# A change to a kernel

A Trainium2 kernel in raw Bass. Each change is traced through the code before it is run; then its result is given, and at the end why.

## The inputs

From the reference program:

~~~python
kernel_name = 'mk_hybrid_d1_jaxref_r4_18c4ee'
~~~

The reference program's inputs, by name, type and shape:

~~~text
L0_attn_a_x: float32 [16, 512, 256]
L0_attn_a_Wq: float32 [256, 256]
L0_attn_a_Wk: float32 [256, 256]
L0_attn_a_Wv: float32 [256, 256]
L0_attn_a_Wo: float32 [256, 256]
L0_attn_b_Wq: float32 [256, 256]
L0_attn_b_bq: float32 [256]
L0_attn_b_Wk: float32 [256, 256]
L0_attn_b_bk: float32 [256]
L0_attn_b_Wv: float32 [256, 256]
L0_attn_b_bv: float32 [256]
L0_attn_b_Wf: float32 [16, 256]
L0_attn_b_bf: float32 [16]
L0_attn_b_Wo: float32 [256, 256]
L0_attn_b_bo: float32 [256]
L0_ffn_router_w: float32 [64, 256]
L0_ffn_w_gate: float32 [64, 256, 192]
L0_ffn_w_up: float32 [64, 256, 192]
L0_ffn_w_down: float32 [64, 192, 256]
L0_ffn_ws_gate_up: float32 [256, 384]
L0_ffn_ws_down: float32 [192, 256]
~~~

## The kernel

This version passes the check below. Parts that the changes do not touch are left out, as marked.

~~~python
import numpy as np
def wait(eng, sem, value):
    if not isinstance(value, int) or value > 0:
        eng.wait_ge(sem, value)
def passed_by(eng, passed):
    eng.sem_inc(passed, 1)
def walk(eng, total, trip, look_back, stages):
    deepest = max(lag for lag, _ in stages)
    lead = trip * -(-(deepest + look_back) // trip)
    def step(s, k, peeled):
        for lag, stage in stages:
            if not peeled or 0 <= s - lag < total:
                stage(s - lag, (k - lag) % trip)
    for s in range(lead):
        step(s, s % trip, True)
    with eng.Fori(lead // trip, total // trip) as i:
# ... lines 17 to 22 left out
def attention_project(nc, dram, x_in, wq, wk, wv, const, ahead):
    import concourse.bass as bass
# ... lines 25 to 28 left out
    P, D, H, DK = 128, 256, 16, 16
    TPB, TRIP = 4, 8
    S = TPB * P
    SEQS = 16
    TILES = SEQS * TPB
    HALF = DK // 2
    with ExitStack() as ctx:
        def sb(name, shape, dt=fp32):
            return ctx.enter_context(nc.sbuf_tensor("a1_" + name, shape, dt))
# ... lines 38 to 77 left out
        def _(sp):
# ... lines 79 to 83 left out
            def load(n, k):
                j, u = k % TPB, k % 2
                wait(sp, xn_done, n - TRIP + 1)
                sp.dma_start(xt[:, k, :], x_in[bass.ds(n * P, P), :]).then_inc(x_loaded[k], 16)
            def store_v(n, k):
                if k % TPB == TPB - 1:
                    sp.wait_ge(v_copied, n + 1)
                    first = (n - TPB + 1) * P
                    sp.dma_start(dram["v"][bass.ds(first, S), :].rearrange("(t p) d -> p t d", p=P), v[:, k // TPB]).then_inc(v_stored[k // TPB], 16)
# ... lines 93 to 104 left out
        def _(pool):
# ... lines 106 to 108 left out
            def inverse_deviation(n, k):
                j, u = k % TPB, k % 2
                pool.wait_ge(mv_done, n + 1)
                nc.gpsimd.tensor_tensor(var_eps[:, u], mean_var[:, j, 1:2], eps[:], ALU.add).then_inc(ve_done, 1)
# ... lines 113 to 119 left out
            def rotated(n, k):
# ... lines 121 to 123 left out
                nc.gpsimd.tensor_tensor(qk[:, u, :], rot_cos[:, u, :], rot_sin[:, u, :], ALU.add).then_inc(qk_done, 1)
# ... lines 125 to 206 left out
                j, u = k % TPB, k % 2
                pe.wait_ge(xn_done, n + 1)
                wait(pe, xnT_done, n)
                for c in range(2):
                    last = nc.tensor.transpose(ps_x[:, c, :], xn[:, j, c * P:(c + 1) * P], ident[:])
                last.then_inc(x_turned, 1)
            def project(n, k):
                j, u = k % TPB, k % 2
                pe.wait_ge(xnT_done, n + 1)
                wait(pe, rot_done, n - 1)
                for c in range(2):
                    last = nc.tensor.matmul(ps_qk[u][:], xnT[:, u, c, :], w_qk[:, c, :], start=c == 0, stop=c == 1)
                last.then_inc(qk_projected, 1)
                wait(pe, v_copied, n - 1)
                for c in range(2):
                    last = nc.tensor.matmul(ps_v[u][:], xnT[:, u, c, :], w_v[:, c, :], start=c == 0, stop=c == 1)
                last.then_inc(v_projected, 1)
            def turn_qk(n, k):
                j, u = k % TPB, k % 2
                pe.wait_ge(qk_done, n + 1)
                wait(pe, rest_done, n - 1)
                for g in range(4):
                    last = nc.tensor.transpose(ps_t[u][:, g, :], qk[:, u, g * P:(g + 1) * P], ident[:])
                last.then_inc(qk_turned, 1)
            walk(pe, TILES, TRIP, TRIP, [(2, turn_x), (3, project), (5, turn_qk)])
def attention_mix(nc, dram, x_in, x_out, const):
    import concourse.bass as bass
    from concourse import mybir
    from contextlib import ExitStack
    fp32, bf16 = mybir.dt.float32, mybir.dt.bfloat16
    ALU, ACT, AX = mybir.AluOpType, mybir.ActivationFunctionType, mybir.AxisListType
    P, D, H, DK, S = 128, 256, 16, 16, 512
    SEQS, QT = 16, S // P
    PAIRS = H // 2
    PERIOD = 2 * PAIRS
    TOTAL = SEQS * PAIRS
    HALF = H // 2
    VW = 2 * DK
    Q_PARTS = (0, 0, 1, 1, 0, 2)
    K_PARTS = (0, 1, 0, 1, 2, 0)
    MAX_SLOTS = 3
    ROW = ((0, 16, 32, 48, 64, 80), (64, 80, 96, 0, 16, 32))
    SHIFT_ROW = (96, 48)
    K_ALL = (98, 112)
    L_TURN, L_S, L_MIX, L_OCOPY, L_OTURN = 1, 6, 8, 9, 10
    L_ATT, L_OUT, L_STORE = (10, 12), (11, 13), 14
    def turns_in_order(order, total):
        at, n = {}, 0
        for s in range(total):
            for name, lag, every, phase in order:
                if 0 <= s - lag < TOTAL and (s - lag) % every == phase:
                    at[name, s] = n
                    n += 1
        return at
    M_RING, S_RING = 2, 3
    M_ORDER = [("max0", 0, 1, 0), ("max1", 0, 1, 0), ("shift", L_TURN, 4, 3), ("output", L_OTURN, 2, 1), ("max2", 0, 1, 0), ("max3", 0, 1, 0),
               ("out0", L_OUT[0], PAIRS, PAIRS - 1), ("out1", L_OUT[1], PAIRS, PAIRS - 1)]
    S_ORDER = [(f"score{i}", L_S, 1, 0) for i in range(8)] + [(f"att{q}", L_ATT[q], PAIRS, PAIRS - 1) for q in range(2)]
    M_AT, S_AT = turns_in_order(M_ORDER, TOTAL + 16), turns_in_order(S_ORDER, TOTAL + 16)
    M_PERIOD, S_PERIOD = 2 * (4 * PAIRS + 2 + PAIRS // 2 + 2), 2 * (8 * PAIRS + 2)
    with ExitStack() as ctx:
        def sb(name, shape, dt=fp32):
            return ctx.enter_context(nc.sbuf_tensor("a2_" + name, shape, dt))
        def pb(name, shape, dt=fp32):
            return ctx.enter_context(nc.psum_tensor("a2_" + name, shape, dt))
        def sem(name):
            return nc.alloc_semaphore("a2_" + name)
        woT = sb("woT", [P, 2, D])
        ident, wo_rows = const["ident_sb"], const["wo_rows"]
        qs = [sb(f"qs{u}", [P, H, S], bf16) for u in range(2)]
        ks = [sb(f"ks{u}", [P, H, S], bf16) for u in range(2)]
        vs = sb("vs", [P, QT, D])
        va = [sb(f"va{u}", [P, QT, H * VW]) for u in range(2)]
        xr = [sb(f"xr{u}", [P, QT, D]) for u in range(2)]
        row_max = sb("row_max", [P, 2, QT, 2, 4])
        high = sb("high", [P, QT, 2, 4], bf16)
        high_low = sb("high_low", [P, QT, 2, 2, 4])
        m_parts = sb("m_parts", [2 * HALF, 2, S], bf16)
        probs = sb("probs", [P, 2, 4, QT, S])
        o_sb = sb("o_sb", [P, 2, S])
# ... lines 287 to 293 stand in the diff
        w_turned, w_copied = sem("w_turned"), sem("w_copied")
        rows_set = [sem(f"rows_set{u}") for u in range(2)]
        va_zeroed, va_ones = sem("va_zeroed"), sem("va_ones")
        first_loaded = [[sem(f"first_loaded{u}{f}") for f in range(2)] for u in range(2)]
        rest_loaded = [[sem(f"rest_loaded{u}{f}") for f in range(2)] for u in range(2)]
        v_loaded, va_done, pool_passed = sem("v_loaded"), sem("va_done"), sem("pool_passed")
        xr_loaded = [sem(f"xr_loaded{u}") for u in range(2)]
        m_loaded = [sem(f"m_loaded{f}") for f in range(2)]
        m_filled, m_drained, s_filled, s_drained = sem("m_filled"), sem("m_drained"), sem("s_filled"), sem("s_drained")
        high_set, high_wide, low_set = sem("high_set"), sem("high_wide"), sem("low_set")
        pv_done, o_copied, rden_done = sem("pv_done"), sem("o_copied"), sem("rden_done")
        stored = [sem(f"stored{q}") for q in range(2)]
        block = ctx.enter_context(nc.Block())
        class Pair:
            def __init__(self, base, k):
                self.base, self.k = base, k
                self.p, self.u = k % PAIRS, k // PAIRS % 2
            def count(self, per_pair, extra):
                return self.base * PERIOD * per_pair + self.k * per_pair + extra
            def ahead(self, pairs):
                return Pair(self.base, self.k + pairs)
        def turn_of(table, per_period, name, step):
            if isinstance(step.base, int):
                return table.get((name, PERIOD * step.base + step.k), -1)
            first = table[name, PERIOD + step.k]
            assert table[name, TOTAL - 2 * PERIOD + step.k] - first == (TOTAL // PERIOD - 3) * per_period
            return step.base * per_period + (first - per_period)
        def m_turn(name, step):
            return turn_of(M_AT, M_PERIOD, name, step)
        def s_turn(name, step):
            return turn_of(S_AT, S_PERIOD, name, step)
        def m_bank(name, step):
            s = step.k if not isinstance(step.base, int) else PERIOD * step.base + step.k
            return ps_m[M_AT[name, s if isinstance(step.base, int) else PERIOD + s] % M_RING]
        def s_bank(name, step):
            s = step.k if not isinstance(step.base, int) else PERIOD * step.base + step.k
            return ps_s[S_AT[name, s if isinstance(step.base, int) else PERIOD + s] % S_RING]
        def walk_pairs(eng, stages):
            deepest = max(lag for lag, _ in stages)
            def step(base, k, peeled):
                for lag, stage in stages:
                    if peeled and not 0 <= PERIOD * base + k - lag < TOTAL:
                        continue
                    stage(Pair(base, k - lag), Pair(base, k))
            for k in range(PERIOD):
                step(0, k, True)
            with eng.Fori(1, TOTAL // PERIOD) as base:
                for k in range(PERIOD):
                    step(base, k, False)
            for k in range(deepest):
                step(TOTAL // PERIOD, k, True)
        @block.sync
        def _(sp):
            def load_qk(b, u, f, slots, loaded):
                for tiles, parts_of, half in ((qs, Q_PARTS, 0), (ks, K_PARTS, 2)):
                    for slot in slots:
                        src = dram["parts"][b, 4 * parts_of[slot] + half + f].rearrange("(g e d) t -> e d g t", e=2, d=DK)
                        for e in range(2):
                            row = ROW[e][slot]
                            sp.dma_start(tiles[u][row:row + DK, f * HALF + e:(f + 1) * HALF:2, :], src[e]).then_inc(loaded[u][f], 16)
            def scores_read(seq, f):
                wait(sp, s_filled, s_turn("score7", seq.ahead(4 * f + 3 + L_S)) + 1)
            def load_m(seq, u, f):
                wait(sp, m_drained, m_turn("shift", seq.ahead(4 * f + 3 + L_TURN)) + 1)
                for e in range(2):
                    for r in range(2):
                        row, at = SHIFT_ROW[e] + r, e * HALF + r * 4
                        sp.dma_start(qs[u][row:row + 1, f * HALF + e:(f + 1) * HALF:2, :], m_parts[at:at + 4, f, :]).then_inc(m_loaded[f], 16)
            def sequence(seq, b, u, last):
                before = seq.ahead(-PAIRS)
                if not last:
                    scores_read(before, 0)
                    load_qk(b + 1, 1 - u, 0, range(MAX_SLOTS), first_loaded)
                    if isinstance(b, int) and b == 0:
                        sp.wait_ge(rows_set[1], 3)
                    load_qk(b + 1, 1 - u, 0, range(MAX_SLOTS, len(Q_PARTS)), rest_loaded)
                load_m(seq, u, 0)
                wait(sp, va_done, b)
                sp.dma_start(vs[:], x_rows(dram["v"], b)).then_inc(v_loaded, 16)
                if not last:
                    scores_read(before, 1)
                    load_qk(b + 1, 1 - u, 1, range(MAX_SLOTS), first_loaded)
# ... lines 376 to 381 stand in the diff
            for f in range(2):
                load_qk(0, 0, f, range(MAX_SLOTS), first_loaded)
            sp.wait_ge(rows_set[0], 3)
            for f in range(2):
                load_qk(0, 0, f, range(MAX_SLOTS, len(Q_PARTS)), rest_loaded)
            for b in range(4):
                sequence(Pair(b // 2, b % 2 * PAIRS), b, b % 2, False)
            with sp.Fori(2, SEQS // 2 - 1) as i:
                for u in range(2):
                    sequence(Pair(i, u * PAIRS), 2 * i + u, u, False)
            for b in (SEQS - 2, SEQS - 1):
                sequence(Pair(b // 2, b % 2 * PAIRS), b, b % 2, b == SEQS - 1)
        @block.gpsimd
        def _(pool):
            def heads_of(u):
                return va[u][:].rearrange("p t (h w) -> p t h w", w=VW)
            for u in range(2):
                nc.gpsimd.memset(ks[u][32:64, 1::2, :], -1.0).then_inc(rows_set[u], 1)
                nc.gpsimd.memset(qs[u][32:64, 1::2, :], 0.0).then_inc(rows_set[u], 1)
                nc.gpsimd.memset(ks[u][96:98, 0::2, :], -1.0).then_inc(rows_set[u], 1)
                pool.wait_ge(rows_set[u], 3)
            for u in range(2):
                nc.gpsimd.memset(va[u][:], 0.0).then_inc(va_zeroed, 1)
            pool.wait_ge(va_zeroed, 2)
            for u in range(2):
                nc.gpsimd.memset(heads_of(u)[:, :, :, DK:DK + 1], 1.0).then_inc(va_ones, 1)
            pool.wait_ge(va_ones, 2)
            def split(n, step):
                if n.k % 4 != 3:
                    return
                group = n.k // 4
                pool.wait_ge(m_drained, m_turn("max3", n) + 1)
                passed_by(pool, pool_passed)
                nc.gpsimd.tensor_copy(high[:], row_max[:, group % 2]).then_inc(high_set, 1)
                pool.wait_ge(high_set, quarter(n))
                passed_by(pool, pool_passed)
                nc.gpsimd.tensor_copy(high_low[:, :, :, 0, :], high[:]).then_inc(high_wide, 1)
                pool.wait_ge(high_wide, quarter(n))
                nc.gpsimd.tensor_tensor(high_low[:, :, :, 1, :], row_max[:, group % 2], high_low[:, :, :, 0, :], ALU.subtract).then_inc(low_set, 1)
            def spread(n, step):
                if n.p != 0:
                    return
                pool.wait_ge(v_loaded, eighth(n, 16))
                wait(pool, pv_done, n.count(2, -2 * PAIRS))
                passed_by(pool, pool_passed)
                for t in range(QT):
                    last = nc.gpsimd.tensor_copy(heads_of(n.u)[:, t, :, 0:DK], vs[:, t, :].rearrange("p (h d) -> p h d", d=DK))
                last.then_inc(va_done, 1)
            def quarter(n):
                return n.base * (PERIOD // 4) + n.k // 4 + 1
            def eighth(n, per):
                return n.base * (PERIOD // PAIRS * per) + (n.k // PAIRS + 1) * per
            def store(q):
                def stage(n, step):
                    if n.p != PAIRS - 1:
# ... lines 437 to 443 stand in the diff
                pool.wait_ge(stored[q], 16 * SEQS)
        @block.tensor
        def _(pe):
            for i in range(2):
                wait(pe, w_copied, i)
                for c in range(2):
                    last = nc.tensor.transpose(ps_m[0][:, 0, c * P:(c + 1) * P], wo_rows[:, i, c * P:(c + 1) * P], ident[:])
                last.then_inc(w_turned, 1)
            pe.wait_ge(w_copied, 2)
            def max_products(t):
                def stage(n, step):
                    u = n.u
                    if n.p % 4 == 0 and t == 0:
                        pe.wait_ge(first_loaded[u][n.p // 4], 16 * 4 * MAX_SLOTS * (n.base + 1))
                    name = f"max{t}"
                    wait(pe, m_drained, m_turn(name, step) + 1 - M_RING)
                    for e in range(2):
                        rows = slice(ROW[e][0], ROW[e][0] + MAX_SLOTS * DK)
                        last = nc.tensor.matmul(m_bank(name, step)[:, e, :], qs[u][rows, 2 * n.p + e, t * P:(t + 1) * P], ks[u][rows, 2 * n.p + e, :],
                                                start=True, stop=True)
                    last.then_inc(m_filled, 1)
                return stage
            def turn_shift(n, step):
                if n.p % 4 != 3:
                    return
                pe.wait_ge(low_set, n.base * (PERIOD // 4) + n.k // 4 + 1)
                wait(pe, m_drained, m_turn("shift", step) + 1 - M_RING)
                bank = m_bank("shift", step)
                for t in range(QT):
                    last = nc.tensor.transpose(bank[0:2 * HALF, 0, t * P:(t + 1) * P], high_low[:, t].rearrange("p e r g -> p (e r g)"), ident[:])
                last.then_inc(m_filled, 1)
            def scores(i):
                def stage(n, step):
                    u, e, t = n.u, i // QT, i % QT
                    if n.p % 4 == 0 and i == 0:
                        f = n.p // 4
                        pe.wait_ge(rest_loaded[u][f], 16 * 4 * (len(Q_PARTS) - MAX_SLOTS) * (n.base + n.k // PERIOD + 1))
                        pe.wait_ge(rows_set[u], 3)
                        pe.wait_ge(m_loaded[f], n.base * 128 + n.k // PAIRS * 64 + 64)
                    name = f"score{i}"
                    wait(pe, s_drained, s_turn(name, step) + 1 - S_RING)
                    h = 2 * n.p + e
                    nc.tensor.matmul(s_bank(name, step)[:], ks[u][0:K_ALL[e], h, t * P:(t + 1) * P], qs[u][0:K_ALL[e], h, :],
                                     start=True, stop=True).then_inc(s_filled, 1)
                return stage
            def mix_values(second):
                def stage(n, step):
                    t = 2 * (n.k % 2) + second
                    group = n.k // 2
                    if t == 0:
                        pe.wait_ge(s_drained, s_turn("score7", n.ahead(1 + L_S)) + 1)
                        wait(pe, o_copied, n.base * (PERIOD // 2) + group)
                        if n.p == 0:
                            pe.wait_ge(va_done, n.base * 2 + n.k // PAIRS + 1)
                    h0 = 4 * (n.p // 2)
                    for j in range(4):
                        last = nc.tensor.matmul(ps_o[VW * j:VW * (j + 1), :], va[n.u][:, t, (h0 + j) * VW:(h0 + j + 1) * VW],
                                                probs[:, group % 2, j, t, :], start=t == 0, stop=t == QT - 1)
                    last.then_inc(pv_done, 1)
                return stage
            def turn_output(n, step):
                if n.p % 2 != 1:
                    return
                group = n.k // 2
                pe.wait_ge(o_copied, n.base * (PERIOD // 2) + group + 1)
                wait(pe, m_drained, m_turn("output", step) + 1 - M_RING)
                bank = m_bank("output", step)
                for t in range(QT):
                    last = nc.tensor.transpose(bank[:, 0, t * P:(t + 1) * P], o_sb[:, group % 2, t * P:(t + 1) * P], ident[:])
                last.then_inc(m_filled, 1)
            def turn_att(q):
                def stage(n, step):
                    if n.p != PAIRS - 1:
                        return
                    pe.wait_ge(m_drained, m_turn("output", n.ahead(L_OTURN)) + 1)
                    wait(pe, s_drained, s_turn(f"att{q}", step) + 1 - S_RING)
                    bank = s_bank(f"att{q}", step)
                    for t in range(2):
                        for c in range(2):
                            at = (2 * t + c) * P
                            last = nc.tensor.transpose(bank[:, at:at + P], att[:, n.u, 2 * q + t, c * P:(c + 1) * P], ident[:])
                    last.then_inc(s_filled, 1)
                return stage
            def project(q):
                def stage(n, step):
                    if n.p != PAIRS - 1:
                        return
                    pe.wait_ge(s_drained, s_turn(f"att{q}", n.ahead(L_ATT[q])) + 1)
                    wait(pe, m_drained, m_turn(f"out{q}", step) + 1 - M_RING)
                    bank = m_bank(f"out{q}", step)
                    for t in range(2):
                        for c in range(2):
                            last = nc.tensor.matmul(bank[:, 0, t * D:(t + 1) * D], attT[:, q, 2 * t + c, :], woT[:, c, :], start=c == 0, stop=c == 1)
                    last.then_inc(m_filled, 1)
                return stage
            walk_pairs(pe, [(0, max_products(0)), (L_S, scores(0)), (L_S, scores(1)), (L_MIX + 1, mix_values(1)),
                            (0, max_products(1)), (L_S, scores(2)), (L_S, scores(3)), (L_TURN, turn_shift), (L_OTURN, turn_output),
                            (0, max_products(2)), (L_S, scores(4)), (L_S, scores(5)), (L_MIX, mix_values(0)),
                            (0, max_products(3)), (L_S, scores(6)), (L_S, scores(7)),
                            (L_ATT[0], turn_att(0)), (L_ATT[1], turn_att(1)), (L_OUT[0], project(0)), (L_OUT[1], project(1))])
        @block.vector
        def _(dve):
            for i in range(2):
                dve.wait_ge(w_turned, i + 1)
                for c in range(2):
                    last = nc.vector.tensor_copy(woT[:, c, i * P:(i + 1) * P], ps_m[0][:, 0, c * P:(c + 1) * P])
                last.then_inc(w_copied, 1)
            def maxima(t):
                def stage(n, step):
                    name = f"max{t}"
                    dve.wait_ge(m_filled, m_turn(name, step) + 1)
                    nc.vector.tensor_reduce(row_max[:, n.k // 4 % 2, t, :, n.p % 4], m_bank(name, step)[:], AX.X, ALU.max).then_inc(m_drained, 1)
                return stage
            def copy_shift(n, step):
                if n.p % 4 != 3:
                    return
                f = n.p // 4
                dve.wait_ge(m_filled, m_turn("shift", step) + 1)
                wait(dve, m_loaded[f], n.base * 128 + n.k // PAIRS * 64)
                nc.vector.tensor_copy(m_parts[:, f, :], m_bank("shift", step)[0:2 * HALF, 0, :]).then_inc(m_drained, 1)
            def normalise(n, step):
                if n.p % 2 != 1:
                    return
                group = n.k // 2
                dve.wait_ge(m_filled, m_turn("output", step) + 1)
                heads = m_bank("output", step)[:, 0, :].rearrange("p (t j w) -> p t j w", t=QT, w=VW)
                nc.vector.reciprocal(rden[:, group % 2], heads[:, :, :, DK]).then_inc(rden_done, 1)
                dve.wait_ge(rden_done, n.base * (PERIOD // 2) + group + 1)
                h0 = 4 * (n.p // 2)
                dst = att[:, n.u, :, h0 * DK:(h0 + 4) * DK].rearrange("p t (j d) -> p t j d", d=DK)
                over = rden[:, group % 2].rearrange("p t (j o) -> p t j o", o=1).to_broadcast([P, QT, 4, DK])
                nc.vector.tensor_tensor(dst, heads[:, :, :, 0:DK], over, ALU.mult).then_inc(m_drained, 1)
            def residual(q):
                def stage(n, step):
                    if n.p != PAIRS - 1:
                        return
# ... lines 580 to 588 stand in the diff
        @block.scalar
        def _(act):
            def exponentials(i):
                def stage(n, step):
                    group, j, t = n.k // 2, 2 * (n.k % 2) + i // QT, i % QT
                    if j == 0:
                        wait(act, pv_done, n.count(2, t + 1 - 2 * QT))
                    name = f"score{i}"
                    act.wait_ge(s_filled, s_turn(name, step) + 1)
                    nc.scalar.activation(probs[:, group % 2, j, t, :], s_bank(name, step)[:], ACT.Exp, scale=DK ** -0.5).then_inc(s_drained, 1)
                return stage
            def copy_output(n, step):
                if n.p % 2 != 1:
                    return
                group = n.k // 2
                act.wait_ge(pv_done, n.count(2, 2))
                wait(act, m_filled, m_turn("output", n.ahead(L_OTURN - 4)) + 1)
                nc.scalar.activation(o_sb[:, group % 2, :], ps_o[:], ACT.Copy).then_inc(o_copied, 1)
            def copy_att(q):
                def stage(n, step):
                    if n.p != PAIRS - 1:
                        return
                    act.wait_ge(s_filled, s_turn(f"att{q}", step) + 1)
                    nc.scalar.activation(attT[:, q], s_bank(f"att{q}", step)[:].rearrange("p (a b) -> p a b", b=P), ACT.Copy).then_inc(s_drained, 1)
                return stage
            walk_pairs(act, [(L_S, exponentials(0)), (L_S, exponentials(1)), (L_OCOPY, copy_output)]
                       + [(L_S, exponentials(i)) for i in range(2, 8)] + [(L_ATT[0], copy_att(0)), (L_ATT[1], copy_att(1))])
def moe_front(nc, tag, dram, x_in, x_out, const):
    from concourse import mybir
    from contextlib import ExitStack
    fp32, bf16 = mybir.dt.float32, mybir.dt.bfloat16
    ALU, ACT, AX = mybir.AluOpType, mybir.ActivationFunctionType, mybir.AxisListType
    P, D, T, E, SF, CAP = 128, 256, 8192, 64, 192, 128
    SR = SF - P
    TILES, TPR = T // P, 4
    ROUNDS, S = TILES // TPR, TPR * P
    XB, RB, HELD = 3, 4, 4
    XT = 10
    MARK = -1e30
    GROUP = 4
    GROUPS = E // GROUP
    slots, slots_f = const["slots"], const["slots_f"]
    L_NORM, L_LOGITS, L_GATE = 1, 2, 3
    EARLY = ROUNDS // 2
    COUNTED = ROUNDS + L_GATE
    ASSIGN = [COUNTED + k // 2 for k in range(GROUPS)]
    def shared_at(r):
        return 2 * r + 2 if r < EARLY else r + EARLY + 2
    STEPS = shared_at(ROUNDS - 1) + 3
    with ExitStack() as ctx:
        def sb(name, shape, dt=fp32):
            return ctx.enter_context(nc.sbuf_tensor(f"{tag}f_" + name, shape, dt))
        def pb(name, shape, dt=fp32):
            return ctx.enter_context(nc.psum_tensor(f"{tag}f_" + name, shape, dt))
        def sem(name):
            return nc.alloc_semaphore(f"{tag}f_" + name)
        w_gu, w_d = const["ws_gate_up_sb"], const["ws_down_sb"]
        ident, rw_rows, spare_row = const["ident_sb"], const["rw_rows"], const["spare_row_sb"]
        rwT = sb("rwT", [P, 2, E])
        minus_half = sb("minus_half", [P, 1])
        eps = sb("eps", [P, 1])
        zeros = sb("zeros", [P, D + E])
        along = sb("along", [P, P])
        up_to = sb("up_to", [P, P], bf16)
        past = sb("past", [P, P], bf16)
        ones = sb("ones", [E, 1], bf16)
        later_tiles = sb("later_tiles", [P, 2 * E], bf16)
        x = sb("x", [P, XB, TPR, D])
        stats = sb("stats", [P, 2, TPR, 6])
        mean_var = sb("mean_var", [P, 2, TPR, 2])
        var_eps = sb("var_eps", [P, 2, TPR, 1])
        rstd = sb("rstd", [P, 2, TPR, 1])
        row = sb("row", [P, RB, TPR, D + E])
        x_turned = sb("x_turned", [P, 2, XT * S])
        top8 = sb("top8", [P, 2, TPR, 8])
        marked = sb("marked", [P, 2, TPR, E])
        logit = sb("logit", [P, 2, TPR, E])
        expd = sb("expd", [P, 2, TPR, E])
        picked = sb("picked", [P, 2, TPR, E])
        total = sb("total", [P, 2, TPR, 1])
        chosen = sb("chosen", [P, E, 1 + TILES], bf16)
        reached = sb("reached", [E, E, CAP], bf16)
        rise = sb("rise", [E, 2, GROUP, P], bf16)
# ... lines 672 to 677 left out
        xr = sb("xr", [P, 2, TPR, D])
        xo = sb("xo", [P, 2, TPR, D])
# ... lines 680 to 688 left out
        stored = [sem(f"stored{k}") for k in range(2)]
# ... lines 690 to 701 left out
        def in_turn(stages):
            for s in range(STEPS):
                for at, stage, items in stages:
# ... lines 705 to 708 left out
        def _(sp):
# ... lines 710 to 712 left out
            def load_residual(r):
                wait(sp, stored[r % 2], 16 * (r // 2))
                sp.dma_start(xr[:, r % 2], rounds_of(x_in, r)).then_inc(xr_loaded[r % 2], 16)
            def store_rows(s):
                sp.wait_ge(gate_done, s + 1)
                sp.dma_start(rounds_of(dram["rows"], s), row[:, s % RB]).then_inc(row_stored[s % RB], 16)
            def store(r):
                sp.wait_ge(added, 2 * (r + 1))
                sp.dma_start(rounds_of(x_out, r), xo[:, r % 2]).then_inc(stored[r % 2], 16)
# ... lines 722 to 735 left out
            for k in range(2):
                sp.wait_ge(stored[k], 16 * ROUNDS // 2)
        @block.gpsimd
        def _(pool):
# ... lines 740 to 751 left out
            def inverse_deviation(s):
                pool.wait_ge(mv_done, TPR * (s + 1))
                nc.gpsimd.tensor_tensor(var_eps[:, s % 2], mean_var[:, s % 2, :, 1:2], eps[:].rearrange("p (t o) -> p t o", o=1).to_broadcast([P, TPR, 1]),
                                        ALU.add).then_inc(ve_done, 1)
# ... lines 756 to 759 left out
            def gates(s):
                pool.wait_ge(recip_done, s + 1)
                wait(pool, row_stored[s % RB], 16 * (s // RB))
                nc.gpsimd.tensor_tensor(row[:, s % RB, :, D:], picked[:, s % 2], total[:, s % 2].to_broadcast([P, TPR, E]), ALU.mult).then_inc(gate_done, 1)
            def add(r):
                pool.wait_ge(xr_loaded[r % 2], 16 * (r // 2 + 1))
                for q in range(2):
                    half = xo[:, r % 2, 2 * q:2 * q + 2, :]
                    pool.wait_ge(down_copied, 2 * r + q + 1)
                    nc.gpsimd.tensor_tensor(half, half, xr[:, r % 2, 2 * q:2 * q + 2, :], ALU.add).then_inc(added, 1)
            in_turn([(lambda i: i, inverse_deviation, ROUNDS), (lambda i: i + L_GATE, gates, ROUNDS), (lambda r: shared_at(r) + 1, add, ROUNDS)])
        @block.vector
        def _(dve):
# ... lines 773 to 789 left out
            def normalise(s):
# ... lines 791 to 793 left out
                for t in range(TPR):
                    nc.vector.tensor_scalar(row[:, s % RB, t, 0:D], x[:, s % XB, t, :], mean_var[:, s % 2, t, 0:1], rstd[:, s % 2, t],
# ... lines 796 to 811 left out
            def pick(s):
# ... lines 813 to 816 left out
                nc.vector.tensor_reduce(total[:, s % 2], picked[:, s % 2], AX.X, ALU.add).then_inc(total_done, 1)
# ... lines 818 to 831 left out
            def count_below(k):
                dve.wait_ge(place_ready, k + 1)
                for j in range(GROUP):
                    e = GROUP * k + j
                    wait(dve, below_done, e - 1)
                    nc.vector.tensor_scalar(below[:, e % 2, :], (ps_l, ps_c)[k % 2][:, j * P:(j + 1) * P], spare_row[:], None, ALU.is_le, ALU.add,
# ... lines 838 to 846 left out
            nc.vector.scalar_tensor_tensor(number[:], ps_x[:, 0, 0:E], float(P), count[:], ALU.mult, ALU.add).then_inc(number_done, 1)
# ... lines 848 to 850 left out
            for out in (slots, slots_f):
                nc.vector.scalar_tensor_tensor(out[:], number[:], float(-P), empty[:], ALU.add, ALU.add).then_inc(slots_done, 1)
            dve.wait_ge(slots_done, 2)
        @block.scalar
        def _(act):
# ... lines 856 to 872 left out
            def copy_down(r):
                wait(act, stored[r % 2], 16 * (r // 2))
                for q in range(2):
                    act.wait_ge(down_done, 2 * r + q + 1)
                    nc.scalar.activation(xo[:, r % 2, 2 * q:2 * q + 2, :], ps_d[q][:], ACT.Copy).then_inc(down_copied, 1)
# ... lines 878 to 884 left out
        def _(pe):
# ... lines 886 to 891 left out
            def turn_x(q):
                def stage(s):
                    pe.wait_ge(xn_done, TPR * s + 2 * q + 2)
                    wait(pe, x_kept, 2 * s + q)
                    for t in range(2):
                        for c in range(2):
                            last = nc.tensor.transpose(ps_x[:, c, t * P:(t + 1) * P], row[:, s % RB, 2 * q + t, c * P:(c + 1) * P], ident[:])
# ... lines 899 to 970 left out
def moe_experts(nc, tag, dram, x_out, const):
    import concourse.bass as bass
# ... lines 973 to 976 left out
    P, D, T, E, F = 128, 256, 8192, 64, 192
    PAIRS, C = E // 2, 2
# ... lines 979 to 982 left out
    L_SAME, L_TURN, L_GU, L_TURN_H, L_DOWN, L_SCATTER = 2, 3, 4, 5, 6, 7
    with ExitStack() as ctx:
        def sb(name, shape, dt=fp32):
            return ctx.enter_context(nc.sbuf_tensor(f"{tag}e_" + name, shape, dt))
# ... lines 987 to 995 left out
        repeated = sb("repeated", [P, PAIRS])
        slots_1 = sb("slots_1", [P, PAIRS], u32)
# ... lines 998 to 1015 left out
        def in_turn(stages):
            for s in range(PAIRS + max(lag for lag, _ in stages)):
                for lag, stage in stages:
                    if 0 <= s - lag < PAIRS:
                        stage(s - lag)
        @block.sync
        def _(sp):
            for i in range(WB, PAIRS):
# ... lines 1024 to 1029 left out
        def _(pool):
            def gather(i):
                k = i % XB
                wait(pool, h_done, 2 * (i - XB + 1))
                for j in range(2):
                    pool.indirect_dma_start(xg[:, k, j, :], None, dram["rows"][:, :],
                                            bass.IndirectOffsetOnAxis(slots[:, 2 * i + j:2 * i + j + 1], 0)).then_inc(gathered[k], 16)
            def scatter(i):
# ... lines 1038 to 1041 left out
                for j, index in ((1, slots_1[:, i:i + 1]), (0, slots[:, 2 * i:2 * i + 1])):
                    pool.indirect_dma_start(x_out[:, :], bass.IndirectOffsetOnAxis(index, 0), y[:, i % YB, j, :], None,
                                            compute_op=ALU.add).then_inc(scattered, 16)
            in_turn([(L_SCATTER, scatter), (0, gather)])
            pool.wait_ge(scattered, 32 * PAIRS)
# ... lines 1047 to 1111 left out
        def _(dve):
            nc.vector.tensor_scalar(last_rows[:], spare_row[:], float(T), None, ALU.add).then_inc(rows_done, 1)
            dve.wait_ge(rows_done, 1)
            nc.vector.tensor_scalar(aside[:], slots_f[:], -1.0, last_rows[:], ALU.mult, ALU.add).then_inc(aside_done, 1)
            dve.wait_ge(aside_done, 1)
            def compare(i):
                dve.wait_ge(spread_0, i + 1)
                wait(dve, y0_ready, i - DB + 1)
                nc.vector.tensor_scalar(same[:, i % DB, :], ps_r[:], slots_f[:, 2 * i + 1:2 * i + 2], None, ALU.is_equal, ALU.add,
                                        accum_out=repeated[:, i:i + 1]).then_inc(same_done, 1)
            def set_aside(i):
                dve.wait_ge(same_done, i + 1)
                nc.vector.scalar_tensor_tensor(slots_1[:, i:i + 1], aside[:, 2 * i + 1:2 * i + 2], repeated[:, i:i + 1], slots_f[:, 2 * i + 1:2 * i + 2],
                                               ALU.mult, ALU.add).then_inc(slots_1_done, 1)
# ... lines 1126 to 1138 left out
def forget_attention(nc, x_in, x_out, const):
    import concourse.bass as bass
# ... lines 1141 to 1144 left out
    P, D, H, DK, B = 128, 256, 16, 16, 8
# ... lines 1146 to 1154 left out
    L_NORM, L_TURN, L_VF, L_LOGS, L_FEED, L_PHI, L_UPTO, L_EXPAND, L_S, L_PV, L_OUT, L_ADD = 1, 2, 3, 4, 6, 7, 8, 10, 11, 12, 13, 14
    def place(h):
        return h % 8 // PAIR * 4 + h // 8 * PAIR + h % PAIR
    with ExitStack() as ctx:
        def sb(name, shape, dt=fp32):
            return ctx.enter_context(nc.sbuf_tensor("b_" + name, shape, dt))
# ... lines 1161 to 1212 left out
        xo = sb("xo", [P, B, D])
# ... lines 1214 to 1220 left out
        stored = [sem(f"stored{k}") for k in range(B)]
# ... lines 1222 to 1229 left out
        def group_rows(t, n):
            return t.rearrange("(s c) d -> s c d", s=STEPS)[:, bass.ds(n * COLS, COLS), :]
        def in_turn(stages):
            for s in range(GROUPS + max(lag for lag, _ in stages)):
                for lag, stage in stages:
# ... lines 1235 to 1237 left out
        def _(sp):
# ... lines 1239 to 1241 left out
            def store(n):
                sp.wait_ge(added, n + 1)
                sp.dma_start(group_rows(x_out, n), xo[:, n % B, :]).then_inc(stored[n % B], 16)
            in_turn([(0, load), (HOLD - 1, store)])
            for k in range(B):
                sp.wait_ge(stored[k], 16 * GROUPS // B)
        @block.gpsimd
        def _(pool):
# ... lines 1250 to 1254 left out
            def inverse_deviation(n):
                pool.wait_ge(mv_done, n + 1)
                nc.gpsimd.tensor_tensor(var_eps[:, n % 2], mean_var[:, n % 4, 1:2], eps[:], ALU.add).then_inc(ve_done, 1)
# ... lines 1258 to 1278 left out
        def _(dve):
            nc.vector.tensor_reduce(odd_even[:], head_rows[:].rearrange("p (i j) -> p j i", j=PAIR), AX.X, ALU.add).then_inc(masks_done, 1)
            nc.vector.tensor_reduce(den_row[:], ident[:, DK:P:VW], AX.X, ALU.add).then_inc(masks_done, 1)
            nc.vector.tensor_reduce(first_row[:], ident[:, 0:32 * TERMS:32], AX.X, ALU.add).then_inc(masks_done, 1)
            nc.vector.tensor_scalar(minus_b[:], b_qk[:], -1.0, None, ALU.mult).then_inc(masks_done, 1)
            nc.vector.tensor_scalar(plus_one[:], b_qk[:], 1.0, None, ALU.add).then_inc(masks_done, 1)
# ... lines 1285 to 1290 left out
            nc.vector.tensor_scalar(no_exp[:], odd_even[:], -NO_EXP, NO_EXP, ALU.mult, ALU.add).then_inc(masks_done, 1)
            nc.vector.tensor_scalar(far[:], odd_even[:], -FAR, FAR, ALU.mult, ALU.add).then_inc(masks_done, 1)
# ... lines 1293 to 1295 left out
            for half in range(HALVES):
                nc.vector.tensor_scalar(q_plus_one[:, half, :], far[:], plus_one[:, half:half + 1], None, ALU.add).then_inc(masks_done, 1)
# ... lines 1298 to 1339 left out
            def features(n):
# ... lines 1341 to 1344 left out
                if blk < HALVES:
                    for j in range(PAIR):
                        last = nc.vector.scalar_tensor_tensor(q_bd[:, sg % 2, half, :, j, :], ps_p[:].rearrange("p (g t) -> p g t", t=P),
                                                              q_plus_one[:, half, j:j + 1], e_qk[:, n % 2, j, :].rearrange("p (g t) -> p g t", t=P),
                                                              ALU.add, ALU.max)
                else:
                    last = nc.vector.scalar_tensor_tensor(kT[:, sg % 2, half, :], ps_p[:], plus_one[:, blk:blk + 1], e_qk[:, n % 2, 0, :], ALU.add, ALU.max)
# ... lines 1352 to 1370 left out
            def add(n):
                dve.wait_ge(out_ready, n + 1)
                wait(dve, stored[n % B], 16 * (n // B))
                nc.vector.tensor_tensor(xo[:, n % B, :], ps_w[:].rearrange("p i a -> p (i a)")[:, D:2 * D], xt[:, n % HOLD, :], ALU.add).then_inc(added, 1)
            in_turn([(L_ADD, add), (0, statistics), (0, aggregate), (L_PHI, features), (L_S, weigh(0)), (L_S, weigh(1)), (L_S, weigh(2)),
                     (L_OUT, invert), (L_OUT, divide), (L_S, weigh(3)), (L_NORM, normalise), (L_VF, negative_gates), (L_LOGS, gate_logs)])
        @block.scalar
        def _(act):
# ... lines 1379 to 1423 left out
            in_turn([(L_VF, evacuate_values), (L_PV, copy_output), (L_TURN, evacuate_x), (L_LOGS, gate_exponentials), (L_OUT, copy_att),
                     (L_UPTO, decays), (L_FEED, exponentials)])
        @block.tensor
        def _(pe):
# ... lines 1428 to 1504 left out
            in_turn([(L_VF, project_values), (L_S, scores), (L_PV, mix_values), (L_TURN, turn_x), (L_OUT, turn_output), (L_FEED, project_features),
                     (L_OUT, turn_att), (L_UPTO, sum_logs), (L_OUT, project_out)])
def held_constants(nc, ctx, a):
    from concourse import mybir
    fp32 = mybir.dt.float32
    P, D, E, SF, STEPS = 128, 256, 64, 192, 16
# ... lines 1511 to 1546 left out
def program(nc, a):
# ... lines 1548 to 1550 left out
    P, D, T, E, SEQS, S = 128, 256, 8192, 64, 16, 512
# ... lines 1552 to 1559 left out
    def mixture(tag, x_in, x_out):
        with (nc.sbuf_tensor(tag + "_slots", [P, E], u32) as slots, nc.sbuf_tensor(tag + "_slots_f", [P, E], fp32) as slots_f,
              nc.sbuf_tensor(tag + "_w_gu", [P, PAIRS_HELD, 2, 2, 2, F], fp32) as w_gu, nc.sbuf_tensor(tag + "_w_d", [F // 2, PAIRS_HELD, 2, 2, D], fp32) as w_d):
            const = dict(held, slots=slots, slots_f=slots_f, w_gu=w_gu, w_d=w_d, w_gate=a["L0_ffn_w_gate"], w_up=a["L0_ffn_w_up"], w_down=a["L0_ffn_w_down"])
            with nc.cleanup_on_exit():
                moe_front(nc, tag, routed, x_in, x_out, const)
            with nc.cleanup_on_exit():
                moe_experts(nc, tag, routed, x_out, const)
# ... lines 1568 to 1581 left out
    P, S, DK, T = 128, 512, 16, 8192
# ... lines 1583 to 1587 left out
    step, col = p // 8, p % 8
# ... lines 1589 to 1617 left out
~~~

## The check

Each version is built for the chip and then run in the instruction-level simulator with its race detector on. The run must end, and the outputs must be finite and agree with the reference within bounds. A version can fail by a data race, a semaphore race, a deadlock, NaN or inf, wrong values, a read of memory that it has not written, or a refusal by the build. The simulator fills memory that was never written with NaN and refuses most reads of bytes that still belong to an earlier tile.

## Change 1, to the kernel above

~~~diff
--- before.py
+++ after.py
@@ -287,7 +287,7 @@
         rden = sb("rden", [P, 2, QT, 4])
         att = sb("att", [P, 2, QT, D])
         attT = sb("attT", [P, 2, 4, P])
-        xo = sb("xo", [P, 2, 2, D])
+        xo = sb("xo", [P, 2, 2, 2, D])
         ps_m = [pb(f"ps_m{u}", [P, 2, S]) for u in range(M_RING)]
         ps_s = [pb(f"ps_s{u}", [P, S]) for u in range(S_RING)]
         ps_o = pb("ps_o", [P, S])
@@ -376,6 +376,8 @@
                     load_qk(b + 1, 1 - u, 1, range(MAX_SLOTS, len(Q_PARTS)), rest_loaded)
                 load_m(seq, u, 1)
                 wait(sp, m_drained, m_turn("out1", before.ahead(-1 + L_OUT[1])) + 1)
+                for q in range(2):
+                    wait(sp, stored[q], 16 * (b - 1))
                 sp.dma_start(xr[u][:], x_rows(x_in, b)).then_inc(xr_loaded[u], 16)
             def x_rows(t, b):
                 return t[bass.ds(b * S, S), :].rearrange("(t p) d -> p t d", p=P)
@@ -437,7 +439,7 @@
                         return
                     pool.wait_ge(m_drained, m_turn(f"out{q}", n.ahead(L_OUT[q])) + 1)
                     row = n.base * (2 * S) + (n.k // PAIRS) * S + q * 2 * P
-                    pool.dma_start(x_out[bass.ds(row, 2 * P), :].rearrange("(t p) d -> p t d", p=P), xo[:, q]).then_inc(stored[q], 16)
+                    pool.dma_start(x_out[bass.ds(row, 2 * P), :].rearrange("(t p) d -> p t d", p=P), xo[:, n.u, q]).then_inc(stored[q], 16)
                 return stage
             walk_pairs(pool, [(L_TURN, split), (L_S, spread), (L_OUT[0] + 1, store(0)), (L_OUT[1] + 1, store(1))])
             for q in range(2):
@@ -580,9 +582,8 @@
                     dve.wait_ge(m_filled, m_turn(f"out{q}", step) + 1)
                     if q == 0:
                         dve.wait_ge(xr_loaded[n.u], n.base * 16 + n.k // PERIOD * 16 + 16)
-                    wait(dve, stored[q], n.base * 32 + n.k // PAIRS * 16)
                     out = m_bank(f"out{q}", step)[:, 0, :].rearrange("p (t d) -> p t d", d=D)
-                    nc.vector.tensor_tensor(xo[:, q], out, xr[n.u][:, 2 * q:2 * q + 2, :], ALU.add).then_inc(m_drained, 1)
+                    nc.vector.tensor_tensor(xo[:, n.u, q], out, xr[n.u][:, 2 * q:2 * q + 2, :], ALU.add).then_inc(m_drained, 1)
                 return stage
             walk_pairs(dve, [(0, maxima(0)), (0, maxima(1)), (L_TURN, copy_shift), (L_OTURN, normalise), (0, maxima(2)), (0, maxima(3)),
                              (L_OUT[0], residual(0)), (L_OUT[1], residual(1))])
~~~

### Trace

1. The diff, in order.
- `xo` goes from `[P, 2, 2, D]` to `[P, 2, 2, 2, D]`: 4096 to 8192 bytes per partition, with a new leading slot index.
- On sync, `wait(sp, stored[q], 16 * (b - 1))` for both q is added before the `xr[u]` load.
- On gpsimd, the store reads `xo[:, n.u, q]`; `stored[q]` is unchanged.
- On vector, the wait on `stored[q]` goes, and the add writes `xo[:, n.u, q]`.

2. Shape and legality. `xo[:, n.u, q]` is `[P, 2, D]`, which matches `out` and `xr[n.u][:, 2 * q:2 * q + 2, :]`. `n.u` is `k // PAIRS % 2`, a Python integer even when `base` is a register, and negative k still folds to 0 or 1. Only one input of the add is in PSUM, as before. The store reads the slot that the residual with the same n wrote. Legal.

3. Space. The printed tensors of `attention_mix` total about 185 KiB: probs 64, qs and ks 64, va 16, xr 8, att 8, xo 8, then vs, o_sb, attT, woT, m_parts and small ones. The held constants are left out, so the full total cannot be formed. Nothing printed shows an overflow of about 208 KiB.

4. Is the overwrite of `xo` still guarded? The residual for sequence b overwrites the slot of b-2. Stores through b-2 make 16*(b-1) on each `stored[q]`. Sync waits for that value, then loads `xr[u]`; vector waits `xr_loaded[n.u]` at q == 0, and q == 1 follows in its queue. For b = 0 and 1 the values are -16 and 0, which `wait` skips; b = 2 gives 16, b = 15 gives 224. Inside the loop, 2*i + u gives the same numbers. By count the guard is right, provided the value means what it should.

5. Can the new wait deadlock? Store q of b-2 issues at pool step 8b-9+12 = 8b+3 or 8b-9+14 = 8b+5. Work up to there needs the q/k loads, `load_m` and v load for sequence b, all earlier in sync's queue. Its residual needs `xr_loaded` for b-2, also earlier. The wait ends.

6. Does 16*(b-1) prove that store b-2 landed? The Trainium skill's DMA page says that each DMA adds 16 by separate engine completions, and that two DMAs in flight on one semaphore can fill an intermediate wait. So: can store b-1 be in flight on the same `stored[q]` while sync still waits for b-2?
Before the change, `wait(dve, stored[q], n.base * 32 + n.k // PAIRS * 16)` held residual b-1 until store b-2 was complete, and store b-1 follows that residual through `m_drained`. One store at a time was in flight per semaphore. That line is removed.
Now residual b-1 waits only on `xr_loaded` for b-1, which sync issued after 16*(b-2), that is, after store b-3.

7. Does another chain order them? Take b = 4. Store 2 issues at pool steps 35 and 37, store 3 at steps 43 and 45. Sync's wait for 48 sits in `sequence` 4. What needs sync to pass it?
- `max_products` of sequence 5, steps 40 to 47: `first_loaded` for b+1 is issued earlier in `sequence` 4.
- `copy_shift` of sequence 5 at step 44 waits for `m_loaded` of sequence 4, issued earlier.
- Scores of sequence 5 start at step 46 and need `load_m` of sequence 5, after the wait. Too late.
- `spread` of sequence 5 is at pool step 46, after both stores.
- Residual 4 is at steps 50 and 52. Too late.
Nothing makes pool wait for store 2 before issuing store 3. Both sit on the pool queue, but the skill says that the same queue does not order DMA completion. So `stored[q]` at 48 can be reached with some of store 3's increments standing in for store 2's.

8. Correction to step 4: the count alone does not protect the slot. Were the wait met that way, residual 4 could overwrite `xo[:, 0, q]` while store 2 still reads it. That data hazard follows from the ambiguous wait. Pool's final wait for `16 * SEQS` takes the full sum and is sound. The `xr` overwrite stays guarded by `m_drained` for out1 of b-2.

9. Weighing. Shapes, counts and progress hold. The fault is one `stored[q]` shared by two stores that may be in flight together, with a wait on an intermediate value. The missing order is structural and repeats from b = 2 on, whatever the timing; an actual overwrite needs an unusually slow store. The forecast is a semaphore race at the new sync wait.

Verdict before the run: it fails with a semaphore race (chance of passing: 8 in 100).

### Result

The version failed with a semaphore race.

~~~text
SemaphoreRace: Pool (I-2687) increments semaphore 131:a2_stored0 from 16 to 32 and is not ordered after SP (I-2015)'s wait for it >= 16, which can be met by Pool (I-2626) (incremented it to 16) and also by this update: on hardware the wait may pass after either.
~~~

## Trying a fix

Step 7 found this fault. At b = 2, SP's wait for `a2_stored0` >= 16 counts store 0 (Pool I-2626), while store 1 (I-2687, 16 to 32) can also meet it. Each `xo` slot needs its own semaphore, which keeps the two stores free to overlap.

~~~diff
--- before.py
+++ after.py
@@ -303,5 +303,5 @@
         high_set, high_wide, low_set = sem("high_set"), sem("high_wide"), sem("low_set")
         pv_done, o_copied, rden_done = sem("pv_done"), sem("o_copied"), sem("rden_done")
-        stored = [sem(f"stored{q}") for q in range(2)]
+        stored = [[sem(f"stored{u}{q}") for q in range(2)] for u in range(2)]
         block = ctx.enter_context(nc.Block())
         class Pair:
@@ -378,5 +378,5 @@
                 wait(sp, m_drained, m_turn("out1", before.ahead(-1 + L_OUT[1])) + 1)
                 for q in range(2):
-                    wait(sp, stored[q], 16 * (b - 1))
+                    wait(sp, stored[u][q], seq.base * 16)
                 sp.dma_start(xr[u][:], x_rows(x_in, b)).then_inc(xr_loaded[u], 16)
             def x_rows(t, b):
@@ -440,9 +440,10 @@
                     pool.wait_ge(m_drained, m_turn(f"out{q}", n.ahead(L_OUT[q])) + 1)
                     row = n.base * (2 * S) + (n.k // PAIRS) * S + q * 2 * P
-                    pool.dma_start(x_out[bass.ds(row, 2 * P), :].rearrange("(t p) d -> p t d", p=P), xo[:, n.u, q]).then_inc(stored[q], 16)
+                    pool.dma_start(x_out[bass.ds(row, 2 * P), :].rearrange("(t p) d -> p t d", p=P), xo[:, n.u, q]).then_inc(stored[n.u][q], 16)
                 return stage
             walk_pairs(pool, [(L_TURN, split), (L_S, spread), (L_OUT[0] + 1, store(0)), (L_OUT[1] + 1, store(1))])
             for q in range(2):
-                pool.wait_ge(stored[q], 16 * SEQS)
+                for u in range(2):
+                    pool.wait_ge(stored[u][q], 16 * SEQS // 2)
         @block.tensor
         def _(pe):
~~~

Before sequence b, slot `u` has had b // 2 stores, so `seq.base * 16` counts them all: 0 for b = 0 and 1, 16 for 2 and 3, 112 for 14 and 15. Store b follows its residual, `xr_loaded` and that wait, so one store per semaphore is in flight. Each ends at 128. SBUF is unchanged. Two more semaphores are needed; left-out allocations make that total uncertain, but exhaustion seems unlikely. Chance of passing: 92 in 100.

The patched version passed the check.

The run confirms that one semaphore per slot and half passes the check; the patched version was not run on a chip. It cures the fault: store b-1 now increments another semaphore, so the next increment after store b-2's comes from store b, whose issue follows sync's wait for store b-2. It keeps both `xo` slots and the moved wait, adds no order between neighbouring stores, and gives up only two more semaphores. The build accepted them, which settles the forecast's open total.

## Why change 1 failed

A wait for an intermediate count of DMA increments is safe only when every later increment is ordered after the wait or after the increments that it counted. The check enforces this, and the Trainium skill's DMA page gives the reason: engine completions of two DMAs in flight can together fill one count.

Before the change, the vector wait on `stored[q]` supplied that order: each store followed its residual, and the residual followed the previous store. On a chip the new sync wait could pass early, and residual 2 could overwrite `xo[:, 0, q]` under store 0. That damage was not run.

The trace in hindsight. Steps 6 and 7 decided it. Their example for b = 4 recounts correctly. Step 6's "waits only on `xr_loaded`" leaves out the wait on `m_filled`, which does not order the stores.

Step 5 is false in "needs the q/k loads, `load_m` and v load for sequence b". The stores of b-2 issue at 8b+3 and 8b+5, while scores and `spread` of sequence b start at 8b+6, so neither that `load_m` nor that v load is needed. Its conclusion stands, and the patched version also ran to the end.

Step 4's "By count the guard is right" holds for the count and carries its own condition; steps 6 to 8 show that the condition is not met. Step 9's "unusually slow store" is a guess. Step 3 left the space total open because of left-out lines; the message comes from a built run, which settles it. The patched version keeps the larger `xo` and passed.

To carry over. When a wait on a semaphore shared by DMAs is moved or removed, check for each remaining wait that every increment it does not count is ordered after that wait or after the increments it counts. If neither order holds, restore one of them or give each slot in flight its own semaphore.
